# Gated linear cross-attention, routed experts, softmax attention and a mixture feed-forward

A Trainium2 kernel in raw Bass, and a series of changes to it. Each change is traced through the code, then its result is given.

The kernel runs four layers in turn on eight sequences of 256 tokens, with one program per engine and hand-written semaphores between them. The first layer walks pairs of sequences in four units per pair: the tensor engine fills `pw[0]`, `pw[1]`, `ps[0]` and `ps[1]`, the scalar engine takes exponentials, and the vector engine forms `Cm`, `stm`, `tmp` and `num`. Gpsimd seeds several semaphores, such as `s_num` and `s_It`, so that the first turns pass waits written for reused buffers. The routed expert layer sends 40 blocks of 128 rows through `pipelined`, which emits peeled turns, a `Fori` body and trailing turns, with two buffers picked by block parity. The later attention layer uses `turns` in the same style, and the result leaves through DMAs to `out`.

## The inputs

The reference program's inputs, by name, type and shape:

~~~text
x: float32 [8, 256, 128]
ctx_1024: float32 [8, 256, 128]
g_xattn: float32 [2]
g_ffn: float32 [2]
L0_xattn_igate_w: float32 [8, 384]
L0_xattn_igate_b: float32 [8]
L0_xattn_fgate_w: float32 [8, 384]
L0_xattn_fgate_b: float32 [8]
L0_xattn_ln_scale: float32 [128]
L0_ffn_gate_w: float32 [128, 8]
L0_ffn_w1: float32 [8, 128, 512]
L0_ffn_w3: float32 [8, 128, 512]
L0_ffn_w2: float32 [8, 512, 128]
L1_xattn_Wq: float32 [128, 128]
L1_xattn_bq: float32 [128]
L1_xattn_Wk: float32 [128, 128]
L1_xattn_bk: float32 [128]
L1_xattn_Wv: float32 [128, 128]
L1_xattn_bv: float32 [128]
L1_xattn_We: float32 [8, 128, 128]
L1_xattn_be: float32 [8, 128]
L1_xattn_Wo: float32 [128, 128]
L1_xattn_bo: float32 [128]
L1_ffn_router_weight: float32 [16, 128]
L1_ffn_e_bias: float32 [16]
L1_ffn_gate_w: float32 [16, 64, 128]
L1_ffn_up_w: float32 [16, 64, 128]
L1_ffn_down_w: float32 [16, 128, 64]
L1_ffn_sh_gate_w: float32 [128, 128]
L1_ffn_sh_up_w: float32 [128, 128]
L1_ffn_sh_down_w: float32 [128, 128]
~~~

## The kernel

This version passes the check below. Parts that the changes do not touch are left out, as marked.

~~~python
from contextlib import ExitStack
import concourse.bass as bass
from concourse import mybir
P = 128
B, S, D = 8, 256, 128
T = B * S
NT = T // P
CH = S // P
H0, DH0 = 8, 16
VW = DH0 + 1
BH = B * H0
E0, F0 = 8, 512
FC0 = F0 // P
NBLK = (2 * T + E0 * (P - 1)) // P
NBLK += NBLK % 2
H1, DH1 = 16, 8
HG, HJ = 4, 4
ST = P // HJ
NU = 2 * CH * HG
SM = 3 * DH1
EO = 8
E1, I1, K1 = 16, 64, 4
# ... lines 23 to 25 left out
TT = 512
LN_EPS = 1e-5
NORM_EPS = 1e-6
NEG = -1.0e30
LOWEST = -3.0e38
ROOT_GUESS = 0x5f3759df
ALU = mybir.AluOpType
ACT = mybir.ActivationFunctionType
AX = mybir.AxisListType
# ... lines 35 to 39 left out
def layout(widths):
    at, out = 0, {}
    for name, w in widths:
        out[name] = (at, at + w)
        at += w
    return out, at
CONST, NCONST = layout([
    ("ident", P), ("future", P), ("before", P), ("of_seq", B), ("neg_of_head", H0),
    ("of_head", H0), ("quarter_of_head", H0), ("quarter_block", H0 * VW), ("block_start", NT), ("result_row", NT), ("spare_row", NBLK),
    ("not_first", P), ("block_index", NBLK * E0), ("rev8", E0),
    ("query_lo", 1), ("key_lo", 1), ("expert_cols", (FC1 - 1) * P),
])
PARAM, NPARAM = layout([
# ... lines 53 to 56 left out
def rd(ap):
    return ap.bitcast(F32R)
class Chain:
    def __init__(self, eng, sem):
        self.eng, self.sem, self.base, self.n, self.turn, self.per = eng, sem, 0, 0, None, 0
    def enter(self, turn, per):
        self.base, self.n, self.turn, self.per = self.base + self.n, 0, turn, per
    def leave(self, turns):
        assert self.n == self.per, (self.n, self.per)
        self.base, self.n, self.turn = self.base + turns * self.per, 0, None
    def value(self):
        return self.base + self.n if self.turn is None else self.turn * self.per + (self.base + self.n)
    def link(self, ins):
        ins.then_inc(self.sem, 1)
        self.n += 1
        self.eng.wait_ge(self.sem, self.value())
def ge(eng, sem, value):
    if not (isinstance(value, int) and value <= 0):
        eng.wait_ge(sem, value)
def pipelined(eng, n, stages, extra=None, peel=0):
    least, most = min(lag for _, lag in stages), max(lag for _, lag in stages)
    first = most + peel
    def turn(k, parity):
        for stage, lag in stages:
            if not isinstance(k, int) or 0 <= k - lag < n + (stage is extra):
                stage(k - lag, (parity - lag) % 2)
    passes = (n + least - first) // 2
    for k in range(least, first):
        turn(k, k % 2)
    with eng.Fori(0, passes) as it:
        for i in range(2):
            turn(it * 2 + (first + i), (first + i) % 2)
    for k in range(first + 2 * passes, n + most):
        turn(k, k % 2)
def loop_pairs(eng, pair):
    with eng.Fori(0, B // 2 - 1) as it:
        pair(it, False)
    pair(B // 2 - 1, True)
def turns(eng, n, ahead, behind, peel, turn):
    first = behind + peel
    passes = (n - ahead - first) // 2
    for k in range(-ahead, first):
        turn(k, k % 2)
    with eng.Fori(0, passes) as it:
        for i in range(2):
            turn(it * 2 + (first + i), (first + i) % 2)
    for k in range(first + 2 * passes, n + behind):
        turn(k, k % 2)
def among(b, n):
    return not isinstance(b, int) or 0 <= b < n
def loads(b, i, units):
    return units * (b // 2 + 1) if isinstance(b, int) else (b - i) * (units // 2) + units
def build(nc, a, scr_x, scr_y, out, stage=9):
    es = ExitStack()
    with es:
        def sb(name, shape, dt=F32, stack=es):
            return stack.enter_context(nc.sbuf_tensor(name, shape, dt))
        def sem(name):
            return es.enter_context(nc.semaphore(name))
        ps = [es.enter_context(nc.psum_tensor(f"bank{i}", [P, 512], F32)) for i in range(4)]
        pw = [es.enter_context(nc.psum_tensor(f"wide{i}", [P, 1024], F32)) for i in range(2)]
# ... lines 118 to 129 left out
        def C(name):
            return con[:, CONST[name][0]:CONST[name][1]]
        def A(name):
            return par[:, PARAM[name][0]:PARAM[name][1]]
# ... lines 134 to 153 left out
        LS = [sb(f"LS{i}", [P, 3 * P], F32, ml) for i in range(2)]
# ... lines 155 to 365 left out
        def _(sp):
# ... lines 367 to 372 left out
            sp.dma_start(scr_x.rearrange("(r p) d -> p r d", p=P),
                         zero[:].unsqueeze(1).broadcast_to([P, NBLK, D + 2])).then_inc(s_clr, 16)
            for b in range(B):
                sp.wait_ge(s_gT, b // 2 + 1)
# ... lines 377 to 387 left out
            if stage == 1:
                sp.wait_ge(s_x1, 1)
                sp.dma_start(out.rearrange("p (t d) -> p t d", d=D), x[:]).then_inc(s_out, 16)
                sp.wait_ge(s_out, 16)
                sp.wait_ge(s_clr, 16)
                return
# ... lines 394 to 397 left out
            sp.wait_ge(s_sc, 16 * 2 * NT)
            sp.dma_start(dw[:], scr_x[:, D:D + 2].rearrange("(j p) w -> p j w", p=P)).then_inc(s_dw, 16)
            def load_block(j, i):
                ge(sp, s_T, j - 1)
                sp.dma_start(xg[i][:], scr_x[bass.ds(j * P, P), 0:D]).then_inc(s_xg[i], 16)
            pipelined(sp, NBLK, [(load_block, 0)], peel=2)
            sp.wait_ge(s_yb, NBLK)
            for dst, name in ((wqs, "wqs"), (wks, "wks")):
                sp.dma_start(dst[:], a[name]).then_inc(c_w, 16)
            sp.dma_start(we[:], a["we"].rearrange("p (e d) -> p e d", d=D)).then_inc(c_w, 16)
            for i in range(2):
                sp.wait_ge(s_ys[i], 16 * (NBLK // 2))
            for q in range(4):
                for k in range(2):
                    at = slice(1 + k * T + q * 4 * P, 1 + k * T + (q + 1) * 4 * P)
                    sp.dma_start(xa[k][:, 4 * q:4 * q + 4, 0:D], scr_y[at, :].rearrange("(t p) d -> p t d", p=P))\
                        .then_inc(s_y2[q], 16)
            if stage == 2:
                sp.wait_ge(s_x2, 4)
                sp.dma_start(out.rearrange("p (t d) -> p t d", d=D), x[:]).then_inc(s_out, 16)
                sp.wait_ge(s_out, 16)
                return
            sp.wait_ge(c_zk, 3)
            def place(k, i):
                if among(k + 1, B):
                    ge(sp, c_V, k)
                    sp.dma_start(ctS[1 - i][:], a["ctxT"][:, bass.ds((k + 1) * S, S)]).then_inc(c_ct[1 - i], 16)
                    sp.wait_ge(c_ks, k + 2)
                    for j in range(HJ):
                        rows = slice(j * ST, (j + 1) * ST)
                        sp.dma_start(Kd[1 - i][rows, :, j, :], Kn[rows, :, :]).then_inc(c_kd[1 - i], 16)
                ge(sp, c_P2, k * NU)
                if among(k + 1, B):
                    sp.dma_start(Kst[1 - i][:], Kn[:]).then_inc(c_kst[1 - i], 16)
                if among(k, B):
                    sp.wait_ge(c_q2, k * 2 + 2)
                    for j in range(HJ):
                        rows = slice(j * ST, (j + 1) * ST)
                        sp.dma_start(Qd[rows, :, j, :], Q2[rows, :, :]).then_inc(c_qd, 16)
            turns(sp, B, 1, 0, 2, place)
            sp.wait_ge(s_x3, B)
            if stage == 3:
                sp.dma_start(out.rearrange("p (t d) -> p t d", d=D), x[:]).then_inc(s_out, 16)
                sp.wait_ge(s_out, 16)
                return
            sp.dma_start(graw[:], a["gu"]).then_inc(d_w, 16)
            sp.dma_start(dn[:], a["down"].rearrange("p (c d) -> p c d", d=D)).then_inc(d_w, 16)
            o4 = out.rearrange("p (t d) -> p t d", d=D)
            for t in range(T // TT):
                sp.wait_ge(d_x4, t + 1)
                k = TT // P
                sp.dma_start(o4[:, t * k:(t + 1) * k, :], x[:, t * k:(t + 1) * k, :]).then_inc(s_out, 16)
            sp.wait_ge(s_out, 16 * (T // TT))
        def ln_stats(dve, v, src, tiles=range(NT), eps=LN_EPS):
            for t in tiles:
                dve.bn_stats(st[:, t, :], src[:, t, :]).then_inc(v.sem, 1)
            v.n += len(tiles)
            dve.wait_ge(v.sem, v.value())
            w = lambda r: lnw[:, r, tiles[0]:tiles[-1] + 1]
            b = lambda r: st[:, tiles[0]:tiles[-1] + 1, r]
            v.link(dve.tensor_tensor(w(0), b(1), b(4), ALU.add))
            v.link(dve.tensor_scalar(w(0), w(0), 0.5, None, ALU.mult))
            v.link(dve.tensor_tensor(w(1), b(1), b(4), ALU.subtract))
            v.link(dve.tensor_tensor(w(1), w(1), w(1), ALU.mult))
            v.link(dve.tensor_tensor(w(2), b(2), b(5), ALU.add))
            v.link(dve.tensor_scalar(w(2), w(2), 1.0 / D, eps, ALU.mult, ALU.add))
            v.link(dve.scalar_tensor_tensor(out=w(3), in0=w(1), scalar=0.25, in1=w(2), op0=ALU.mult, op1=ALU.add))
            inverse_root(dve, v, w(6), w(3), w(5), w(4))
        def inverse_root(dve, v, y, var, half, t):
            v.link(dve.tensor_scalar(t.bitcast(I32), var.bitcast(I32), 1, None, ALU.arith_shift_right))
            v.link(dve.tensor_scalar(y.bitcast(I32), t.bitcast(I32), -1, ROOT_GUESS, ALU.mult, ALU.add))
            v.link(dve.tensor_scalar(half, var, -0.5, None, ALU.mult))
            for _ in range(3):
                v.link(dve.tensor_tensor(t, y, y, ALU.mult))
                v.link(dve.tensor_tensor(t, t, half, ALU.mult))
                v.link(dve.scalar_tensor_tensor(out=y, in0=t, scalar=1.5, in1=y, op0=ALU.add, op1=ALU.mult))
        def ln_apply(dve, dst, src, sem):
            for t in range(NT):
                dve.tensor_scalar(dst[:, t, :], src[:, t, :], lnw[:, 0, t:t + 1], lnw[:, 6, t:t + 1],
                                  ALU.subtract, ALU.mult).then_inc(sem, 1)
        def pick(dve, v, val, eq, sel, top, first, rev, m, n):
            wide = lambda t: t.unsqueeze(2).broadcast_to([P, m, n])
            v.link(dve.tensor_reduce(top, val, AX.X, ALU.max))
            v.link(dve.tensor_tensor(eq, val, wide(top), ALU.is_equal))
            v.link(dve.tensor_tensor(eq, eq, rev.unsqueeze(1).broadcast_to([P, m, n]), ALU.mult))
            v.link(dve.tensor_reduce(first, eq, AX.X, ALU.max))
            v.link(dve.tensor_tensor(sel, eq, wide(first), ALU.is_equal))
            v.link(dve.scalar_tensor_tensor(out=val, in0=sel, scalar=NEG, in1=val, op0=ALU.mult, op1=ALU.add))
        @block.vector
        def _(dve):
# ... lines 488 to 490 left out
            ln_stats(dve, v, x)
            ln_apply(dve, xn, x, s_xn)
            dve.wait_ge(s_con, 16)
            dve.wait_ge(s_par, 16)
# ... lines 495 to 507 left out
            IG, FG, AZ, EZ, L, LF, CS, AA, MM, ONE = range(10)
# ... lines 509 to 534 left out
            vh = lambda t: t.rearrange("p (h w) -> p h w", w=VW)
            def prepare(it, i):
                b = it * 2 + i
                dve.wait_ge(s_free, it * 2 + (i + 1))
                dve.tensor_scalar(rd(LS[i][:]), ahl[:], con[:, bass.ds(CONST["of_seq"][0] + b, 1)], None,
                                  ALU.mult).then_inc(s_ls, 1)
                dve.tensor_tensor(Ks[i][:].rearrange("p (h d) -> p h d", d=DH0),
                                  vh(vaug[:, b * CH, :])[:, :, 0:DH0],
                                  wT[:, 0, bass.ds(b * H0, H0)].unsqueeze(2).broadcast_to([P, H0, DH0]),
                                  ALU.mult).then_inc(s_ks, 1)
            def pair(it, last):
                for u in range(4):
                    i, c = u // 2, u % 2
                    b = it * 2 + i
                    dve.wait_ge(s_S, it * 4 + (u + 1))
                    dve.wait_ge(s_D, it * 4 + (u + 1))
                    dve.wait_ge(s_PV, it * 4 + (u + 1))
                    dve.tensor_tensor(Cm[u % 2][:], pw[1][:], Dm[u % 2][:], ALU.mult).then_inc(s_C, 1)
                    if c == 0:
                        dve.wait_ge(s_st, it * 2 + (i + 1))
                        dve.tensor_tensor(stm[:], ps[1][:, 0:H0 * VW], C("quarter_block"), ALU.mult).then_inc(s_stm, 1)
                        dve.wait_ge(s_PV, it * 4 + (u + 3))
                        dve.tensor_copy(num[:, b * CH, :], ps[0][:, 0:H0 * VW]).then_inc(s_num, 1)
                    else:
                        dve.wait_ge(s_I, it * 2 + (i + 1))
                        dve.tensor_tensor(vh(tmp[:]), vh(ps[1][:, 256:256 + H0 * VW]),
                                          wT[:, 1, bass.ds(b * H0, H0)].unsqueeze(2).broadcast_to([P, H0, VW]),
                                          ALU.mult).then_inc(s_It, 1)
                        dve.wait_ge(s_It, it * 2 + (i + 2))
                        dve.wait_ge(s_PV, it * 4 + (u + 3))
                        dve.tensor_tensor(num[:, b * CH + 1, :], tmp[:], ps[0][:, 0:H0 * VW], ALU.add).then_inc(s_num, 1)
                        if not last:
                            prepare(it + 1, i)
            for i in range(2):
                prepare(0, i)
            loop_pairs(dve, pair)
            dve.wait_ge(s_num, NT + 1)
            n4 = num[:].rearrange("p t (h w) -> p (t h) w", w=VW)
            th = lambda t: t.rearrange("p (b c h) -> p b c h", c=CH, h=H0)
            v.link(dve.tensor_scalar(den[:], n4[:, :, DH0], -1.0, None, ALU.mult))
            v.link(dve.tensor_tensor(den[:], den[:], n4[:, :, DH0], ALU.max))
            v.link(dve.tensor_tensor(th(den[:]), th(den[:]), wT[:, 2:4, :].rearrange("p c (b h) -> p b c h", h=H0), ALU.max))
            v.link(dve.tensor_scalar(den[:], den[:], NORM_EPS, None, ALU.add))
            v.link(dve.reciprocal(den[:], den[:]))
            v.link(dve.tensor_tensor(xn[:].rearrange("p t (h d) -> p (t h) d", d=DH0), n4[:, :, 0:DH0],
                                     den[:].unsqueeze(2).broadcast_to([P, NT * H0, DH0]), ALU.mult))
            ln_stats(dve, v, xn)
            ln_apply(dve, xn, xn, s_v)
            v.n += NT
            dve.wait_ge(s_v, v.value())
            v.link(dve.tensor_tensor(xn[:], xn[:], lnsg[:].unsqueeze(1).broadcast_to([P, NT, D]), ALU.mult))
            dve.tensor_tensor(x[:], x[:], xn[:], ALU.add).then_inc(s_x1, 1)
            dve.wait_ge(s_x1, 1)
            if stage == 1:
                return
            dve.wait_ge(s_wl, 2 + 2 * E0)
            dve.wait_ge(s_clr, 16)
            ln_stats(dve, v, x)
            ln_apply(dve, xn, x, s_xn)
            te = lambda t: t.rearrange("p (t e) -> p t e", e=E0)
            tile1 = lambda t: t.unsqueeze(2).broadcast_to([P, NT, E0])
            pr, eq, s1, s2, tc, inc, pos, one = (rt[:, i, :] for i in range(8))
            dve.memset(one, 1.0).then_inc(s_v, 1)
            v.n += 1
# ... lines 599 to 632 left out
            b3 = lambda t: t.rearrange("p (j e) -> p j e", e=E0)
            v.link(dve.tensor_tensor(b3(cmpb[0:1, :]), b3(C("block_index")[0:1, :]),
                                     ex[0:1, 1, :].unsqueeze(1).broadcast_to([1, NBLK, E0]), ALU.is_ge))
            v.link(dve.tensor_reduce(bcol[:, 0, :], b3(cmpb[0:1, :]), AX.X, ALU.add))
            v.link(dve.tensor_scalar(bcol[:, 1, :], bcol[:, 0, :], float(E0 - 1), float(F0), ALU.min, ALU.mult))
            dve.tensor_copy(boff[:], bcol[:, 1, :]).then_inc(s_be, 1)
            def split_tokens(j, i):
                dve.wait_ge(s_T, j + 1)
                ge(dve, s_U, j - 1)
                dve.tensor_copy(rd(xgh[i][:]), ps[0][:, 0:P]).then_inc(s_xp, 1)
                dve.wait_ge(s_xp, j * 2 + 1)
                dve.tensor_tensor(rd(xgl[i][:]), ps[0][:, 0:P], xgh[i][:], ALU.subtract).then_inc(s_xp, 1)
            def hidden(j, i):
                dve.wait_ge(s_U, j + 1)
                dve.wait_ge(s_sg, j + 1)
                ge(dve, s_H, j - 1)
                dve.tensor_tensor(hb[i][:], sg[i][:], pw[1][:, i * F0:(i + 1) * F0], ALU.mult).then_inc(s_hb, 1)
            def block_out(j, i):
                dve.wait_ge(s_Y, j + 1)
                if isinstance(j, int):
                    ge(dve, s_ys[i], 16 * (j // 2))
                else:
                    dve.wait_ge(s_ys[i], (j - i) * 8)
                dve.tensor_copy(row[i][:], rows[:, bass.ds(j, 1)])
                dve.tensor_copy(wt[i][:], dw[:, bass.ds(j, 1), 1]).then_inc(s_rw, 1)
                dve.wait_ge(s_rw, j + 1)
                dve.tensor_scalar(yb[i][:], ps[3][:, 0:P], wt[i][:], None, ALU.mult).then_inc(s_yb, 1)
            dve.wait_ge(s_dw, 16)
            v.link(dve.tensor_scalar(cmpb[:, 0:NBLK], dw[:, :, 0], 0.0, None, ALU.is_equal))
            v.link(dve.tensor_tensor(cmpb[:, 0:NBLK], cmpb[:, 0:NBLK], C("spare_row"), ALU.mult))
            v.link(dve.tensor_tensor(rows[:], dw[:, :, 0], cmpb[:, 0:NBLK], ALU.add))
            pipelined(dve, NBLK, [(split_tokens, -1), (hidden, 0), (block_out, 2)], peel=2)
            def prepare_attention():
                for i in range(2):
                    dve.memset(vp[i][:], 0.0).then_inc(c_z, 1)
                dve.memset(mp[:], 0.0).then_inc(c_z, 1)
                dve.wait_ge(c_z, 3)
                for i in range(2):
                    dve.memset(vp[i][:, :, :, DH1:DH1 + 1], 1.0).then_inc(c_z, 1)
                dve.wait_ge(c_z, 5)
                v.link(dve.tensor_scalar(bqs[:], A("bq"), float(DH1) ** -0.5, None, ALU.mult))
                dve.wait_ge(c_w, 48)
                v.link(dve.tensor_reduce(wem[:], we[:].rearrange("p e d -> p d e"), AX.X, ALU.add))
                v.link(dve.tensor_scalar(wem[:], wem[:], tg[:, 2:3], 1.0 / EO, ALU.mult, ALU.mult))
                v.link(dve.tensor_reduce(bem[:], A("be"), AX.X, ALU.add))
                v.link(dve.tensor_scalar(bem[:], bem[:], tg[:, 2:3], 1.0 / EO, ALU.mult, ALU.mult))
                dve.tensor_copy(bemb[:], bem[:, 0:1].broadcast_to([P, P])).then_inc(c_wa, 1)
                dve.wait_ge(c_wp, 1)
                dve.tensor_copy(wc[:], ps[0][:, 0:P]).then_inc(c_wc, 1)
                dve.scalar_tensor_tensor(out=cb[:], in0=A("bo"), scalar=tg[:, 2:3], in1=ps[0][:, P:2 * P],
                                         op0=ALU.mult, op1=ALU.add).then_inc(c_wc, 1)
                dve.wait_ge(c_wc, 2)
            if stage > 2:
                prepare_attention()
            for q in range(4):
# ... lines 688 to 691 left out
            dve.wait_ge(s_x2, 4)
            if stage == 2:
                return
            ln_stats(dve, v, x)
            ln_apply(dve, xn, x, s_xn)
            dve.wait_ge(s_xn, 3 * NT)
            v.link(dve.tensor_tensor(x[:], x[:], cb[:].unsqueeze(1).broadcast_to([P, NT, D]), ALU.add))
            def take_max(b, n):
                c, g, half = n // 8, n // 2 % 4, n % 2
                dve.wait_ge(c_P1, b * NU + (n + 1))
                h = g * HJ + half * 2
                dve.tensor_reduce(mx[:, c, h:h + 2], pw[0][:, half * 512:(half + 1) * 512]
                                  .rearrange("p (j t) -> p j t", t=S), AX.X, ALU.max).then_inc(c_R, 1)
            def split_max(b):
                dve.wait_ge(c_R, b * NU + NU)
                ge(dve, c_MT, b)
                col = lambda k: mp[:].rearrange("p c g (j r) -> p c (g j) r", r=ST)[:, :, :, SM + k]
                dve.tensor_scalar(rd(col(0)), mx[:], -1.0, None, ALU.mult).then_inc(c_mp, 1)
                dve.wait_ge(c_mp, b * 2 + 1)
                dve.scalar_tensor_tensor(out=rd(col(1)), in0=mx[:], scalar=-1.0, in1=col(0),
                                         op0=ALU.mult, op1=ALU.subtract).then_inc(c_mp, 1)
            def add_values(b, i):
                dve.wait_ge(c_V, b + 1)
                ge(dve, c_PV, (b - 1) * HG)
                dve.tensor_tensor(vp[i][:, :, :, 0:DH1],
                                  ps[0][:, 0:CH * D].rearrange("p (c h d) -> p c h d", h=H1, d=DH1),
                                  A("bv").rearrange("p (h d) -> p h d", d=DH1).unsqueeze(1).broadcast_to([P, CH, H1, DH1]),
                                  ALU.add).then_inc(c_vp, 1)
            def add_max(b, i):
                dve.wait_ge(c_MT, b + 1)
                dve.wait_ge(c_qs, b + 1)
                ge(dve, c_qd, b * 64)
                for k in range(2):
                    dve.tensor_tensor(rd(Q2[:, 2 * k:2 * k + 2, :]), Qs[i][:, 2 * k:2 * k + 2, :],
                                      ps[k][:].rearrange("p (g s) -> p g s", s=S), ALU.add).then_inc(c_q2, 1)
# ... lines 727 to 737 left out
            def residual3(b, i):
                dve.wait_ge(c_Y, b + 1)
                dve.tensor_tensor(x[:, bass.ds(b * CH, CH), :], x[:, bass.ds(b * CH, CH), :],
                                  ps[3][:, 0:CH * D].rearrange("p (c d) -> p c d", d=D), ALU.add).then_inc(s_x3, 1)
# ... lines 742 to 767 left out
            SC, SB, ACC = (r1[:, i, :] for i in range(3))
# ... lines 769 to 776 left out
            W = [r4[:, i, :] for i in range(12)]
# ... lines 778 to 837 left out
        def _(act):
# ... lines 839 to 844 left out
            IG, FG, AZ, EZ, L, LF, CS, AA, MM, ONE = range(10)
# ... lines 846 to 855 left out
            with act.Fori(0, B // 2) as it:
                for u in range(4):
# ... lines 858 to 862 left out
                    act.wait_ge(s_C, it * 4 + (u + 1))
                    act.activation(Dm[u % 2][:], pw[0][:], ACT.Exp).then_inc(s_D, 1)
                    act.wait_ge(s_w[u % 2], it * 32 + (16 * (u // 2 + 1)))
                    act.activation(rd(wh[:, bass.ds((it * 4 + u) * F0, F0)]), wst[u % 2][:], ACT.Copy)\
# ... lines 867 to 877 left out
            def silu(j, i):
                act.wait_ge(s_G, j + 1)
                ge(act, s_hb, j - 1)
                act.activation(sg[i][:], pw[0][:, i * F0:(i + 1) * F0], ACT.Silu).then_inc(s_sg, 1)
            def copy_hidden(j, i):
                act.wait_ge(s_H, j + 1)
                ge(act, s_Y, j - 1)
                act.activation(hT[i][:], ps[1 + i][:], ACT.Copy).then_inc(s_hT, 1)
# ... lines 886 to 888 left out
            def exponentials(b, n):
                g, c, half = n // 4, n // 2 % 2, n % 2
                act.wait_ge(c_P2, b * NU + (n + 1))
                if n % 4 == 0:
                    ge(act, c_PV, b * HG + (g - 1))
                act.activation(et3[g % 2][c][:, 2 * half:2 * half + 2, :],
                               pw[1][:, half * 512:(half + 1) * 512].rearrange("p (j s) -> p j s", s=S), ACT.Exp)\
                    .then_inc(c_X, 1)
            def copy_sums(b, k):
                act.wait_ge(c_PV, b * HG + (2 * k + 2))
                if k == 0:
                    ge(act, c_OT, b)
                act.activation(o32[:, 2 * k:2 * k + 2, :], ps[2 + k][:].rearrange("p (g s) -> p g s", s=S), ACT.Copy)\
                    .then_inc(c_O, 1)
            def copy_keys(b):
                act.wait_ge(c_K, b + 1)
                ge(act, c_ks, b)
                for g in range(HG):
                    act.activation(k32[:, g, :], ps[g // 2][:, g % 2 * S:(g % 2 + 1) * S], ACT.Identity,
                                   bias=A("bk")[:, g:g + 1]).then_inc(c_k32, 1)
            def round_keys(b):
                act.wait_ge(c_k32, b * HG + HG)
                act.activation(rd(khi[:]), k32[:], ACT.Copy, scale=C("key_lo")).then_inc(c_khi, 1)
            def copy_queries(b, g):
                if g == 0:
                    act.wait_ge(c_Q, b + 1)
                    ge(act, c_qs, b)
                act.activation(q32[:, g, :], ps[g // 2][:, g % 2 * S:(g % 2 + 1) * S], ACT.Identity,
                               bias=bqs[:, g:g + 1], scale=float(DH1) ** -0.5).then_inc(c_q32, 1)
            def round_queries(b):
                act.wait_ge(c_q32, b * HG + HG)
                act.activation(rd(qhi[:]), q32[:], ACT.Copy, scale=C("query_lo")).then_inc(c_qhi, 1)
            def copy_turned(b):
                act.wait_ge(c_nT, b + 1)
                ge(act, c_Y, b)
                act.activation(onT[:], ps[2][:, 0:CH * P].rearrange("p (c s) -> p c s", s=P), ACT.Copy)\
                    .then_inc(c_nc, 1)
            def attend(k, i):
# ... lines 927 to 932 left out
                for n in range(NU):
                    if among(k - 1, B):
                        exponentials(k - 1, n)
                    if n == 1 and among(k - 2, B):
                        copy_turned(k - 2)
                    if n == 2 and among(k + 1, B):
                        round_keys(k + 1)
                    if 4 <= n < 4 + HG and among(k + 1, B):
                        copy_queries(k + 1, n - 4)
                    if n == 9 and among(k + 1, B):
                        round_queries(k + 1)
                    if n == 11 and among(k - 1, B):
                        copy_sums(k - 1, 0)
                if among(k - 1, B):
                    copy_sums(k - 1, 1)
            act.wait_ge(c_wc, 2)
            turns(act, B, 1, 2, 1, attend)
            if stage == 3:
                return
            act.wait_ge(s_x3, B)
            for i in range(4):
# ... lines 954 to 960 left out
            act.activation(r1[:, 0, :], pw[0][:, 0:NT * E1], ACT.Exp, scale=-1.0).then_inc(d_sg, 1)
            with act.Fori(0, T // TT // 2) as it:
                for n in range(2 * FC1):
                    act.wait_ge(d_G, it * (2 * FC1) + (n + 1))
                    act.wait_ge(d_h1, it * (2 * FC1) + (n + 1))
                    act.activation(sg1[n % 2][:], pw[0][:, n % 2 * TT:(n % 2 + 1) * TT], ACT.Silu).then_inc(d_sl, 1)
        @block.gpsimd
        def _(pool):
            pool.sem_inc(s_free, 2)
            pool.sem_inc(s_PV, 2)
            pool.sem_inc(s_num, 1)
            pool.sem_inc(s_It, 1)
            pool.sem_inc(s_C, 2)
            pool.sem_inc(s_wl, 2)
            pool.wait_ge(s_xT, 4)
            with pool.Fori(0, B // 2) as it:
                for i in range(2):
                    b = it * 2 + i
                    pool.wait_ge(s_free, it * 2 + (i + 1))
                    pool.tensor_tensor(Qm[i][:], xT[:, bass.ds(b * S, S)].unsqueeze(1).broadcast_to([P, H0, S]),
                                       C("quarter_of_head").unsqueeze(2).broadcast_to([P, H0, S]), ALU.mult)\
                        .then_inc(s_qm, 1)
                    for u in (2 * i, 2 * i + 1):
                        pool.wait_ge(s_wh, it * 4 + (u + 1))
                        at = bass.ds((it * 4 + u) * F0, F0)
                        pool.tensor_tensor(rd(wl[:, at]), wst[u % 2][:], wh[:, at], ALU.subtract).then_inc(s_wl, 1)
            if stage == 1:
                return
            pool.wait_ge(s_clr, 16)
            for k in range(2):
# ... lines 991 to 995 left out
            def store_block(j, i):
                pool.wait_ge(s_yb, j + 1)
                pool.sem_inc(s_seen, 1)
                pool.indirect_dma_start(out=scr_y, out_offset=bass.IndirectOffsetOnAxis(row[i][:], axis=0),
                                        in_=yb[i][:], in_offset=None).then_inc(s_ys[i], 16)
            pipelined(pool, NBLK, [(store_block, 0)])
            if stage == 2:
                return
            for i in range(2):
                pool.wait_ge(s_ys[i], 16 * (NBLK // 2))
            for t in (Kd[0], Qd, Kd[1]):
                pool.memset(t[:], 0.0).then_inc(c_zk, 1)
# ... lines 1008 to 1019 left out
            if stage == 3:
                return
            pool.sem_inc(d_Y, 2)
            pool.sem_inc(d_h1, 2)
            pool.sem_inc(d_h, 2)
            for k in range(2):
                at = slice(k * FC1 * P, (k + 1) * FC1 * P)
# ... lines 1027 to 1029 left out
        def _(pe):
            def turn_xn(use, banks):
                for i in range(4):
                    pe.wait_ge(s_xn, use * NT + 4 * (i + 1))
                    for k in range(4):
                        ins = pe.transpose(banks[i][:, k * P:(k + 1) * P], xn[:, 4 * i + k, :], C("ident"))
                    ins.then_inc(s_tr, 1)
# ... lines 1037 to 1040 left out
            for i in range(4):
                pe.wait_ge(s_xT, i + 1)
                pe.matmul(wide[i][0:2 * H0, :], A("gwq"), xT[:, i * 512:(i + 1) * 512], start=True, stop=False)
                pe.matmul(wide[i][0:2 * H0, :], gwc[:], ctxT[:, i * 512:(i + 1) * 512], start=False, stop=True)\
                    .then_inc(s_gps, 1)
            pe.wait_ge(s_t64, 3)
            for k in range(4):
                pe.transpose(ps[0][:, k * BH:(k + 1) * BH], t64[:, k * P:(k + 1) * P], C("ident")[0:BH, 0:BH])\
                    .then_inc(s_wps, 1)
            pe.wait_ge(s_bc, 9)
            pe.wait_ge(s_wT, 1)
            pe.wait_ge(s_gT, 4)
            def exponent(it, u):
                i, c = u // 2, u % 2
                if c == 0:
                    pe.wait_ge(s_ls, it * 2 + (i + 1))
                ge(pe, s_D, it * 4 + u)
                for half in range(2):
                    o = pw[0][:, half * 512:(half + 1) * 512]
                    hs = slice(4 * half, 4 * half + 4)
                    pe.matmul(o, ident_bf[:], future_bf[:], start=True, stop=False)
                    pe.matmul(o, rd(LS[i][:, 2 * P:]), rd(Rm[:, hs, c * P:(c + 1) * P]), start=False, stop=False)
                    ins = pe.matmul(o, rd(LS[i][:, c * P:(c + 1) * P]), rd(dlt[:, hs, :]), start=False, stop=True)
                ins.then_inc(s_E, 1)
            def pair(it, last):
                for u in range(4):
                    i, c = u // 2, u % 2
                    b = it * 2 + i
                    if c == 0:
                        pe.wait_ge(s_ct[i], it * 16 + 16)
                        pe.wait_ge(s_qm, it * 2 + (i + 1))
                    for half in range(2):
                        ins = pe.matmul(pw[1][:, half * 512:(half + 1) * 512], ctS[i][:, c * P:(c + 1) * P],
                                        Qm[i][:, 4 * half:4 * half + 4, c * P:(c + 1) * P], start=True, stop=True)
                    ins.then_inc(s_S, 1)
                    if c == 0:
                        pe.wait_ge(s_ks, it * 2 + (i + 1))
                        pe.wait_ge(s_It, it * 2 + (i + 1))
                        pe.matmul(ps[1][:, 0:H0 * VW], Ks[i][:], vaug[:, b * CH, :], start=True, stop=True)\
                            .then_inc(s_st, 1)
                    if u < 3:
                        exponent(it, u + 1)
                    elif not last:
                        exponent(it + 1, 0)
                    if c == 1:
                        pe.wait_ge(s_stm, it * 2 + (i + 1))
                        pe.wait_ge(s_qS, it * 2 + (i + 1))
                        pe.matmul(ps[1][:, 256:256 + H0 * VW], qS[i][:], stm[:], start=True, stop=True)\
                            .then_inc(s_I, 1)
                    pe.wait_ge(s_C, it * 4 + (u + 3))
                    pe.wait_ge(s_num, it * 4 + (u + 1))
                    for h in range(H0):
                        ins = pe.matmul(ps[0][:, h * VW:(h + 1) * VW], Cm[u % 2][:, h * P:(h + 1) * P],
                                        vaug[:, b * CH + c, h * VW:(h + 1) * VW], start=True, stop=True)
                    ins.then_inc(s_PV, 1)
                    if c == 1:
                        pe.matmul(ps[3][0:32, 0:2], ones_bf[:, 0:32], ones_bf[:, 0:2], start=True, stop=True)\
                            .then_inc(s_free, 1)
            exponent(0, 0)
            loop_pairs(pe, pair)
            pe.wait_ge(s_num, NT + 1)
            if stage == 1:
                return
            turn_xn(1, ps)
            for t in range(NT):
                if t % 4 == 0:
                    pe.wait_ge(s_xT, 5 + t // 4)
                ins = pe.matmul(pw[0][:, t * E0:(t + 1) * E0], xT[:, t * P:(t + 1) * P], A("router0"),
                                start=True, stop=True)
            ins.then_inc(s_lg, 1)
            pe.wait_ge(s_ro, 1)
            pe.matmul(ps[0][:, 0:P], before_bf[:], routed[:], start=True, stop=True)
            pe.matmul(ps[0][:, P:2 * P], ones_bf[:], routed[:], start=True, stop=True).then_inc(s_rk, 1)
            pe.wait_ge(s_be, 1)
            pe.wait_ge(s_w2, 16)
            pe.wait_ge(s_wl, 2 + 2 * E0)
            def tokens(j, i):
                ge(pe, s_xp, j * 2)
                if isinstance(j, int):
                    pe.wait_ge(s_xg[i], 16 * (j // 2 + 1))
                else:
                    pe.wait_ge(s_xg[i], (j - i) * 8 + 16)
                pe.transpose(ps[0][:, 0:P], xg[i][:], C("ident")).then_inc(s_T, 1)
            def up(j, i):
                at = pe.value_load(boff[0:1, bass.ds(j, 1)], min_val=0, max_val=(E0 - 1) * F0)
                pe.wait_ge(s_xp, j * 2 + 2)
                for bank, m, free, ready in ((pw[0], 0, s_sg, s_G), (pw[1], 1, s_hb, s_U)):
                    o = bank[:, i * F0:(i + 1) * F0]
                    ge(pe, free, j - 1)
                    hi, lo = (w[:, bass.ds(at + m * E0 * F0, F0)] for w in (wh, wl))
                    pe.matmul(o, rd(xgh[i][:]), rd(hi), start=True, stop=False)
                    pe.matmul(o, rd(xgh[i][:]), rd(lo), start=False, stop=False)
                    pe.matmul(o, rd(xgl[i][:]), rd(hi), start=False, stop=True).then_inc(ready, 1)
            def turn_hidden(j, i):
                pe.wait_ge(s_hb, j + 1)
                ge(pe, s_hT, j - 1)
                for c in range(FC0):
                    ins = pe.transpose(ps[1 + i][:, c * P:(c + 1) * P], hb[i][:, c * P:(c + 1) * P], C("ident"))
                ins.then_inc(s_H, 1)
            def down(j, i):
                at = pe.value_load(boff[0:1, bass.ds(j, 1)], min_val=0, max_val=(E0 - 1) * F0)
                pe.wait_ge(s_hT, j + 1)
                ge(pe, s_yb, j)
                for c in range(FC0):
                    ins = pe.matmul(ps[3][:, 0:P], hT[i][:, c * P:(c + 1) * P], w2[:, bass.ds(at + c * D, D)],
                                    start=(c == 0), stop=(c == FC0 - 1))
                ins.then_inc(s_Y, 1)
            pipelined(pe, NBLK, [(up, 0), (tokens, -1), (turn_hidden, 1), (down, 2)], peel=2)
            if stage == 2:
                return
            pe.wait_ge(s_yb, NBLK)
            pe.wait_ge(c_wa, 1)
            pe.matmul(ps[0][:, 0:P], wem[:], A("wo"), start=True, stop=True)
            pe.matmul(ps[0][:, P:2 * P], bemb[:], A("wo"), start=True, stop=True).then_inc(c_wp, 1)
            pe.wait_ge(c_wc, 2)
            def scores_for_max(b, i, n):
# ... lines 1157 to 1161 left out
                pe.matmul(pw[0][:, half * 512:(half + 1) * 512], rd(Qs[i][:, g, c * P:(c + 1) * P]),
                          rd(Kd[i][:, g, 2 * half:2 * half + 2, :]), start=True, stop=True).then_inc(c_P1, 1)
            def scores_less_max(b, i, n):
                g, c, half = n // 4, n // 2 % 2, n % 2
# ... lines 1166 to 1169 left out
                pe.matmul(pw[1][:, half * 512:(half + 1) * 512], rd(Kst[i][:, g, c * P:(c + 1) * P]),
                          rd(Qd[:, g, 2 * half:2 * half + 2, :]), start=True, stop=True).then_inc(c_P2, 1)
            def weighted_sums(b, i, g):
                pe.wait_ge(c_X, b * NU + (4 * g + 4))
# ... lines 1174 to 1184 left out
            def keys(b):
                ge(pe, c_q2, (b - 1) * 2)
                for g in range(HG):
                    ins = pe.matmul(ps[g // 2][:, g % 2 * S:(g % 2 + 1) * S], wks[:, g * P:(g + 1) * P],
                                    ctxT[:, bass.ds(b * S, S)], start=True, stop=True)
                ins.then_inc(c_K, 1)
            def queries(b):
                pe.wait_ge(c_k32, b * HG + HG)
                for g in range(HG):
                    ins = pe.matmul(ps[g // 2][:, g % 2 * S:(g % 2 + 1) * S], wqs[:, g * P:(g + 1) * P],
                                    xT[:, bass.ds(b * S, S)], start=True, stop=True)
                ins.then_inc(c_Q, 1)
            def values(b, i):
                pe.wait_ge(c_ct[i], loads(b, i, 16))
                pe.wait_ge(c_q32, min(b + 2, B) * HG if isinstance(b, int) else b * HG + 2 * HG)
                for c in range(CH):
                    ins = pe.matmul(ps[0][:, c * D:(c + 1) * D], ctS[i][:, c * P:(c + 1) * P], A("wv"),
                                    start=True, stop=True)
                ins.then_inc(c_V, 1)
# ... lines 1204 to 1211 left out
            def turn_sums(b):
                pe.wait_ge(c_O, b * 2 + 2)
                for c in range(CH):
                    for g in range(HG):
                        ins = pe.transpose(ps[2 + c][:, g * P:(g + 1) * P], o32[:, g, c * P:(c + 1) * P], C("ident"))
                ins.then_inc(c_OT, 1)
            def turn_attention(b):
                pe.wait_ge(c_on, b * 2 + 2)
                for c in range(CH):
                    ins = pe.transpose(ps[2][:, c * P:(c + 1) * P], on[:, c, :], C("ident"))
                ins.then_inc(c_nT, 1)
            def attention_out(b):
                pe.wait_ge(c_nc, b + 1)
                for c in range(CH):
                    ins = pe.matmul(ps[3][:, c * D:(c + 1) * D], onT[:, c, :], wc[:], start=True, stop=True)
                ins.then_inc(c_Y, 1)
# ... lines 1228 to 1307 left out
def xn_gates(xn):
    return xn[0:2 * H0, :, :].rearrange("p t d -> p (t d)")
def kernel(**inputs):
# ... lines 1311 to 1316 left out
    for name, arr in arrays.items():
        aps[name] = nc.dram_tensor("in_" + name, arr.shape, mybir.dt.from_np(arr.dtype), kind="ExternalInput").ap()
    out = nc.dram_tensor("out", (P, NT * D), F32, kind="ExternalOutput").ap()
    scr_x = nc.dram_tensor("scratch_x", (NBLK * P, D + 2), F32).ap()
    scr_y = nc.dram_tensor("scratch_y", (1 + 2 * T + NBLK * P, D), F32).ap()
# ... lines 1322 to 1325 left out
def lay_out(np, v):
    f = np.float32
    def tiles(t):
        return t.reshape(NT, P, D).transpose(1, 0, 2)
    x, ctx = v["x"].reshape(T, D), v["ctx_1024"].reshape(T, D)
# ... lines 1331 to 1360 left out
    q["gate_b"][:BH, 0] = np.tile(v["L0_xattn_igate_b"], B)
    q["gate_b"][:BH, 1] = np.tile(v["L0_xattn_fgate_b"], B)
# ... lines 1363 to 1402 left out
~~~

## The check

Each version is built for the chip and then run in the instruction-level simulator with its race detector on. The run must end, and the outputs must be finite and agree with the reference within bounds. A version can fail by a data race (a PSUM bank conflict among them), a semaphore race, a deadlock, NaN or inf, wrong values, a read of memory that it has not written, or a refusal by the build. The simulator fills memory that was never written with NaN and refuses most reads of bytes that still belong to an earlier tile.

## Change 1, to the kernel above

~~~diff
--- before.py
+++ after.py
@@ -560,7 +560,7 @@
                         dve.tensor_tensor(vh(tmp[:]), vh(ps[1][:, 256:256 + H0 * VW]),
                                           wT[:, 1, bass.ds(b * H0, H0)].unsqueeze(2).broadcast_to([P, H0, VW]),
                                           ALU.mult).then_inc(s_It, 1)
-                        dve.wait_ge(s_It, it * 2 + (i + 2))
+                        dve.wait_ge(s_It, it * 2 + (i + 1))
                         dve.wait_ge(s_PV, it * 4 + (u + 3))
                         dve.tensor_tensor(num[:, b * CH + 1, :], tmp[:], ps[0][:, 0:H0 * VW], ALU.add).then_inc(s_num, 1)
                         if not last:
~~~

The vector engine's wait on `s_It` between writing `tmp` and adding it into `num` is lowered from `it * 2 + (i + 2)` to `it * 2 + (i + 1)`. Two things are to be checked: whether the new threshold, with gpsimd's increment of `s_It` counted, is reached only after the current write of `tmp`, and whether the add into `num` reads `tmp` only once that write has completed.

`pool.sem_inc(s_It, 1)` seeds `s_It` with 1, and the vector engine adds one as each write of `tmp` completes, two per pair. When the write for `it` and `i` is issued, the seed and the earlier writes already total `1 + 2 * it + i`. The new wait asks for `it * 2 + (i + 1)`, the same number. In pair 0 at `i == 0` that number is 1, supplied by the seed alone, so the wait passes while the current write is still running.

The next line, `dve.wait_ge(s_PV, it * 4 + (u + 3))`, waits for the head matmuls of this unit. The tensor engine issues them after `s_C >= it * 4 + (u + 3)`, the product of the same unit, and `s_num >= it * 4 + (u + 1)`, the write of `num` of the unit before. Both instructions precede the `tmp` write on the vector queue, so neither shows that it has finished.

Only queue order remains between the write and the add into `num`. The Trainium skill's VectorE page states that the pipeline drain does not make a same-engine read-after-write safe. The add at `u == 1` of pair 0 reads `tmp` unsynchronized: a data race.

Verdict: it fails with a data race.

Result: the version failed with a data race.

~~~text
RaceCondition: Single-core race (core 0)
READ(tmp) without proper synchronization with prior op WRITE(tmp) which is DVE instruction #88, but this READ is only synchronized with DVE instructions through #87.
Prior Instruction I-496 : DVE TensorTensor out=[dt.float32@tmp_set:[[136, 128], [1, 136]]] in=[dt.float32@bank1_set+256:[[512, 128], [1, 136]], dt.float32@wT_set:R[DVE_tmp_503][[256, 128], [1, 8], [0, 17]]] op=AluOpType.mult  update:S[state_part_scaled]++1
Current Instruction I-509 : DVE TensorTensor out=[dt.float32@num_set:R[DVE_tmp_516][[2176, 128], [1, 136]]] in=[dt.float32@tmp_set:[[136, 128], [1, 136]], dt.float32@bank0_set:[[512, 128], [1, 136]]] op=AluOpType.add  update:S[head_sums_copied]++1
~~~

## Change 2, to the kernel above

~~~diff
--- before.py
+++ after.py
@@ -436,10 +436,6 @@
                         sp.dma_start(Qd[rows, :, j, :], Q2[rows, :, :]).then_inc(c_qd, 16)
             turns(sp, B, 1, 0, 2, place)
             sp.wait_ge(s_x3, B)
-            if stage == 3:
-                sp.dma_start(out.rearrange("p (t d) -> p t d", d=D), x[:]).then_inc(s_out, 16)
-                sp.wait_ge(s_out, 16)
-                return
             sp.dma_start(graw[:], a["gu"]).then_inc(d_w, 16)
             sp.dma_start(dn[:], a["down"].rearrange("p (c d) -> p c d", d=D)).then_inc(d_w, 16)
             o4 = out.rearrange("p (t d) -> p t d", d=D)
@@ -471,8 +467,8 @@
                 v.link(dve.tensor_tensor(t, y, y, ALU.mult))
                 v.link(dve.tensor_tensor(t, t, half, ALU.mult))
                 v.link(dve.scalar_tensor_tensor(out=y, in0=t, scalar=1.5, in1=y, op0=ALU.add, op1=ALU.mult))
-        def ln_apply(dve, dst, src, sem):
-            for t in range(NT):
+        def ln_apply(dve, dst, src, sem, tiles=range(NT)):
+            for t in tiles:
                 dve.tensor_scalar(dst[:, t, :], src[:, t, :], lnw[:, 0, t:t + 1], lnw[:, 6, t:t + 1],
                                   ALU.subtract, ALU.mult).then_inc(sem, 1)
         def pick(dve, v, val, eq, sel, top, first, rev, m, n):
@@ -585,8 +581,6 @@
             v.link(dve.tensor_tensor(xn[:], xn[:], lnsg[:].unsqueeze(1).broadcast_to([P, NT, D]), ALU.mult))
             dve.tensor_tensor(x[:], x[:], xn[:], ALU.add).then_inc(s_x1, 1)
             dve.wait_ge(s_x1, 1)
-            if stage == 1:
-                return
             dve.wait_ge(s_wl, 2 + 2 * E0)
             dve.wait_ge(s_clr, 16)
             ln_stats(dve, v, x)
@@ -647,7 +641,14 @@
                 dve.wait_ge(s_sg, j + 1)
                 ge(dve, s_H, j - 1)
                 dve.tensor_tensor(hb[i][:], sg[i][:], pw[1][:, i * F0:(i + 1) * F0], ALU.mult).then_inc(s_hb, 1)
+            def result_rows():
+                dve.wait_ge(s_dw, 16)
+                v.link(dve.tensor_scalar(cmpb[:, 0:NBLK], dw[:, :, 0], 0.0, None, ALU.is_equal))
+                v.link(dve.tensor_tensor(cmpb[:, 0:NBLK], cmpb[:, 0:NBLK], C("spare_row"), ALU.mult))
+                v.link(dve.tensor_tensor(rows[:], dw[:, :, 0], cmpb[:, 0:NBLK], ALU.add))
             def block_out(j, i):
+                if isinstance(j, int) and j == 0:
+                    result_rows()
                 dve.wait_ge(s_Y, j + 1)
                 if isinstance(j, int):
                     ge(dve, s_ys[i], 16 * (j // 2))
~~~

The change removes two early-stage returns, gives `ln_apply` a `tiles` argument, and adds `result_rows`, called from `block_out` at block 0, while the same computation before `pipelined` stays. Two things are to be checked: whether `result_rows` is emitted once, outside the `Fori`, before `row[i]` is copied from `rows`, and whether the second computation leaves `cmpb`, `rows` and the count of `v` right.

The vector engine's `pipelined` call has lags -1, 0 and 2 with `peel=2`, so `first` is 4 and turns -1 to 3 are emitted with Python integers. `block_out` has lag 2, so its block 0 falls in turn 2, ahead of the `Fori`. Inside the `Fori`, `j` is an expression and `isinstance(j, int)` is false; trailing turns 38 to 41 give `j` 36 to 39. `result_rows` is emitted once, ahead of `dve.tensor_copy(row[i][:], rows[:, bass.ds(j, 1)])`.

Between the two computations the vector queue holds `split_tokens` for blocks 0 to 3 and `hidden` for 0 to 2, which write `xgh`, `xgl` and `hb`. The second computation rebuilds `cmpb[:, 0:NBLK]` from `dw[:, :, 0]` and writes the same values into `rows`; its `s_dw` wait for 16 is already met. Every step goes through `v.link`, which waits for its own increment, so the earlier read of `cmpb` is over before the rewrite, and `rows` is complete before the copy. `v` gains three increments and three counts, all in straight-line code. Under the default `stage=9` the removed returns are not taken, and `tiles` defaults to `range(NT)`.

Verdict: it passes the check.

Result: the version passed the check.

## Change 3, to the kernel above

~~~diff
--- before.py
+++ after.py
@@ -560,7 +560,7 @@
                         dve.tensor_tensor(vh(tmp[:]), vh(ps[1][:, 256:256 + H0 * VW]),
                                           wT[:, 1, bass.ds(b * H0, H0)].unsqueeze(2).broadcast_to([P, H0, VW]),
                                           ALU.mult).then_inc(s_It, 1)
-                        dve.wait_ge(s_It, it * 2 + (i + 2))
+                        dve.wait_ge(s_It, it * 2 + (i + 1))
                         dve.wait_ge(s_PV, it * 4 + (u + 3))
                         dve.tensor_tensor(num[:, b * CH + 1, :], tmp[:], ps[0][:, 0:H0 * VW], ALU.add).then_inc(s_num, 1)
                         if not last:
@@ -969,7 +969,6 @@
             pool.sem_inc(s_free, 2)
             pool.sem_inc(s_PV, 2)
             pool.sem_inc(s_num, 1)
-            pool.sem_inc(s_It, 1)
             pool.sem_inc(s_C, 2)
             pool.sem_inc(s_wl, 2)
             pool.wait_ge(s_xT, 4)
@@ -1075,7 +1074,8 @@
                     ins.then_inc(s_S, 1)
                     if c == 0:
                         pe.wait_ge(s_ks, it * 2 + (i + 1))
-                        pe.wait_ge(s_It, it * 2 + (i + 1))
+                        if i:
+                            pe.wait_ge(s_It, it * 2 + 1)
                         pe.matmul(ps[1][:, 0:H0 * VW], Ks[i][:], vaug[:, b * CH, :], start=True, stop=True)\
                             .then_inc(s_st, 1)
                     if u < 3:
~~~

The change removes gpsimd's increment of `s_It`, lowers the vector engine's wait by one, and keeps the tensor engine's wait only for `i == 1`, at `it * 2 + 1`. Two things are to be checked: whether the vector engine's wait covers the current write of `tmp`, and whether the `i == 0` matmul into `ps[1]` follows the preceding pair's last read of that bank into `tmp`.

The vector engine is now the only writer of `s_It`, which reaches `it * 2 + i + 1` when the write of `tmp` for `it` and `i` completes. The wait that follows asks for that number, so the add into `num` reads a finished `tmp`. At `i == 1` the tensor engine's `it * 2 + 1` stands for the same pair's first read of `ps[1]` into `tmp`, so that place holds too.

At `i == 0` the matmul into `ps[1]` has only `s_ks >= it * 2 + 1` directly before it. In pair 1 this is 3, raised by `prepare(it + 1, 0)` at `u == 1` of pair 0, ahead of the read into `tmp` at `u == 3`. Earlier, at `u == 3`, the tensor engine passed `s_num >= 4`, the seed and the writes of `num` of `u` 0 to 2, and `s_C >= 6`, two seeds and four products. The fourth product precedes that read on the vector queue.

The read may start once `s_I` is raised, while the tensor engine goes on through the head matmuls into pair 1. Its `i == 0` matmul may write bank 1 during the read; disjoint columns do not help within one bank and quadrant. A data race follows.

Verdict: it fails with a data race.

Result: the version failed with a data race.

~~~text
PsumBankConflict: PSUM bank conflict (core 0): PE WRITE(bank1) and the earlier DVE READ(bank1) both use PSUM bank 1, partitions 0-31, and nothing orders them: the earlier instruction is DVE instruction #96 and engine PE is only synchronized with DVE instructions through #95. Two engines may not access one 2048-byte PSUM bank within the same 32-partition quadrant at the same time, reads included and whether or not their bytes overlap (here partitions 0-127 on DVE and 0-127 on PE): the bank is one single-ported RAM per partition and the hardware does not arbitrate. On trn2 the NEFF runs to completion and NRT reports TRAINIUM_NC_ERROR_TYPE_PSUM_COLLISION (NRT_EXEC_COMPLETED_WITH_ERR, code 1004), a colliding read can return corrupted data and a colliding Activation or DVE write is mostly dropped; measured for every pairing of a PE write, an Activation read or write and a DVE read or write in one block, clean across quadrants and across banks. Order the two with a semaphore wait, or put them on different banks. (neuron-cc's scheduler fences such pairs, in a pass concourse does not run; Tile serializes the accesses to each PSUM bank.)
[cut]
~~~
